# A change to a kernel

A Trainium2 kernel in raw Bass for eight cores. Each change is traced through the code before it is run; then its result is given, and at the end why.

## The inputs

From the reference program:

~~~python
kernel_name = 'mk_perceiver_d1_seqx_r4_2c4d3d'
~~~

The reference program's inputs, by name, type and shape, before any split over the cores:

~~~text
x: float32 [32, 64, 256]
ctx_1024: float32 [32, 1601, 256]
fside_1x16xSxS2_0: float32 [1, 16, 64, 1601]
L0_xattn_wq: float32 [256, 16, 16]
L0_xattn_bq: float32 [16, 16]
L0_xattn_wk: float32 [256, 16, 16]
L0_xattn_bk: float32 [16, 16]
L0_xattn_wv: float32 [256, 16, 16]
L0_xattn_bv: float32 [16, 16]
L0_xattn_wo: float32 [16, 16, 256]
L0_xattn_bo: float32 [256]
L0_attn_Wq: float32 [256, 2048]
L0_attn_Wk: float32 [256, 256]
L0_attn_Wv: float32 [256, 256]
L0_attn_Wg: float32 [256, 96]
L0_attn_Wo: float32 [2048, 256]
L0_ffn_W_router: float32 [256, 8]
L0_ffn_b_router: float32 [8]
L0_ffn_W1: float32 [8, 256, 1024]
L0_ffn_b1: float32 [8, 1024]
L0_ffn_W2: float32 [8, 1024, 256]
L0_ffn_b2: float32 [8, 256]
~~~

## The kernel

This version passes the check below. Parts that the changes do not touch are left out, as marked.

~~~python
from contextlib import ExitStack
import numpy as np
import concourse.bass as bass
from concourse import mybir
F32 = mybir.dt.float32
F32R = mybir.dt.float32r
ALU = mybir.AluOpType
ACT = mybir.ActivationFunctionType
AX = mybir.AxisListType
P = 128
NCORES = 8
B_ALL, LQ, D = 32, 64, 256
B = B_ALL // NCORES
S = 1601
TOK = B * LQ
NT = TOK // P
KC = D // P
# ... lines 18 to 20 left out
H, HD = 16, 16
NPAIR = H // 2
PR = 2 * HD
NR, QR, QS_PARTS = 4, 32, 4
GROUPS = 2 * LQ // QR
ROUNDS = KC * GROUPS
NCHUNK, NROUND = B * KC, B * ROUNDS
SP = S + 1
COLS = [(0, 384), (384, 384), (768, 418), (1186, 416)]
HALVES = [(0, 768), (768, S)]
NCOL = len(COLS)
ST = -(-S // P)
LAST = S - (ST - 1) * P
TB = -(-ST // 2)
KEYS_KEPT, SLOTS, TOTALS = 3, 6, 2 * ROUNDS
SUM_TILES = (range(0, 7), range(7, ST))
PARTS = [(k, slice(*of)) for of in ((0, HALVES[1][0]), (HALVES[1][0], SP)) for k in range(KC)]
FIRST_EVENTS = {0: [("k", 1, 0), ("k", 1, 1), ("v", 0)], 1: [("v", 1), ("v", 2), ("k", 1, 2)], 2: [("k", 1, 3), ("v", 3), ("v", 4)],
                3: [("v", 5), ("v", 6)]}
EVENTS = {4: [("k", 0, 0), ("k", 0, 1), ("v", 0)], 5: [("v", 1)], 6: [("k", 0, 2), ("k", 0, 3)], 7: [("v", 2), ("k", 1, 0), ("k", 1, 1)],
          8: [("k", 1, 2), ("k", 1, 3)], 9: [("v", 3)], 10: [("v", 4)], 11: [("v", 5), ("v", 6)]}
# ... lines 42 to 47 stand in the diff
QC = NH * DH // P
CH = GH // 2
# ... lines 50 to 55 stand in the diff
GATES_AT, MASK_AT = (ROUNDS, 1), (6, 1)
FIRST_SCORES_AT, FIRST_TOPS_AT = {(7, 1): 0, (ROUNDS, 0): 1, (ROUNDS, 3): 2}, {(ROUNDS, 0): 0, (ROUNDS, 1): 1, (ROUNDS, 3): 2}
FIRST_EXPS_AT = {(ROUNDS, 0): [(0, 0), (0, 1)], (ROUNDS, 1): [(1, 0), (1, 1)], (ROUNDS, 3): [(2, 0), (2, 1)]}
FIRST_SCALE_AT = {(ROUNDS, 3): [0, 1]}
FIRST_TURN_AT, FIRST_TURNED_AT = {(ROUNDS, 3): [0, 1]}, {(ROUNDS, 3): [0, 1]}
FIRST = 2
IN_HALVES = (UNITS - 2, UNITS - 1)
FILL_AFTER = {1: [0, 1], 2: [2, 3, 4], 3: [5, 6]}
PROJECTED = max(FILL_AFTER) + 1
FIRST_SUMS_AT, FIRST_NORM_AT, TURN_FIRST_AT, KEEP_FIRST_AT = KV + 2, KV + 3, KV + 4, KV + 5
SUM_STEPS = 2
LN = 3
MASKED = -1.0e30
NE, FF = 8, 1024
FC = FF // P
UPB = FC // 2
# ... lines 72 to 74 left out
        self.at, self.end = at, end
class Phase:
    def __init__(self, sync, gpsimd, tensor, scalar, vector, done=None):
        self.sync, self.gpsimd, self.tensor, self.scalar, self.vector, self.done = sync, gpsimd, tensor, scalar, vector, done or {}
class Shared:
    pass
def in_order(b):
    events = LAST_EVENTS if b == B - 1 else EVENTS
# ... lines 83 to 87 left out
def layer_norm(dve, nc, x_all, stats, mv, std, xn, chain, std_ready):
# ... lines 89 to 95 left out
    dve.wait_ge(std_ready, 1)
    for j in range(NT):
        last = nc.vector.tensor_scalar(xn[:, j, :], x_all[:, j, :], mv[:, j, 0:1], std[:, j:j + 1],
                                       ALU.subtract, ALU.mult)
    return last
def layer_norm_root(pool, nc, std, minus_half, chain, std_ready):
    pool.wait_ge(chain, 2 * NT + 1)
    nc.gpsimd.tensor_tensor(std[:, :], std[:, :], minus_half[:, :], ALU.pow).then_inc(std_ready, 1)
def cross_attention(nc, dram, sb, bank, sem, keep):
    ident, heads, x_all, bo_x = keep.ident, keep.heads, keep.x_all, keep.bo_x
    early, scored, late = keep.early, keep.scored, keep.late
    pair = lambda where, name, shape: [sb(where, name + part, shape, F32R) for part in ("_high", "_low")]
    cT_high = sb(early, "cT_high", [P, KC, SP], F32R)
    low_at = early.at
    cT = [cT_high, sb(early, "cT_low", [P, KC, SP], F32R)]
    raw_c = sb(Region(low_at, early.end), "raw_c", [P, KC, SP])
    wk, wv = pair(early, "wk", [P, KC, D]), pair(early, "wv", [P, KC, D])
    raw_wk, raw_wv = sb(early, "raw_wk", [P, KC, D]), sb(early, "raw_wv", [P, KC, D])
    keep.when_projected = Region(keep.early_again.at, early.at)
    KT = sb(early, "KT", [P, KEYS_KEPT, ST, QS_PARTS, QR])
    keep.when_keys_used, keep.always = Region(keep.when_projected.end, early.at), Region(early.at, early.end)
    bias = sb(scored, "bias", [P, ROUNDS, NR, ST * QR])
    V = [sb(late, f"V{r}", [P, ST, D]) for r in range(2)]
    probs = [sb(late, f"probs{r}", [P, NR, ST * QR]) for r in range(2)]
    PT = sb(late, "PT", [P, SLOTS // 2, 2, NR, ST * QR])
    QM = sb(late, "QM", [P, KC, B, 2, LQ])
    raw_out = [sb(late, f"raw_out{r}", [P, GROUPS, QR]) for r in range(2)]
    by_query = sb(late, "by_query", [P, NPAIR, HD])
    fold, same_query = sb(late, "fold", [P, 2, NR * HD]), sb(late, "same_query", [P, QR])
# ... lines 125 to 131 stand in the diff
    stats, mv, std = sb(late, "q_stats", [P, NT, 6]), sb(late, "q_mv", [P, NT, 2]), sb(late, "q_std", [P, NT])
# ... lines 133 to 140 stand in the diff
    late_loaded, bias_loaded = sem("late_loaded"), [sem(f"bias_loaded{n}") for n in range(ROUNDS)]
    w_step, bq_ready, pads_zeroed = sem("w_step"), sem("bq_ready"), sem("pads_zeroed")
    half_ready, chain, std_ready, normed = sem("half_ready"), sem("q_chain"), sem("q_std_ready"), sem("q_normed")
    xT_filled, xT_kept, q_filled, q_kept = sem("q_xT_filled"), sem("q_xT_kept"), sem("q_filled"), sem("q_kept")
# ... lines 145 to 151 stand in the diff
    def before_projection(b, event):
        return b * EVENTS_OF_BATCH + in_order(b).index(event)
    def projected(b, event):
        return before_projection(b, event) + 1
    def bank_of(b, event):
        return proj_bank[before_projection(b, event) % 2]
    def last_of_half(b, half):
        return max(b * EVENTS_OF_BATCH + n + 1 for n, event in enumerate(in_order(b)) if half_of(event) == half)
    def keys_of(n):
        return KT[:, (n + 1) % KEYS_KEPT, :, :, :]
    def tiles_of(f):
        return range(2 * f, min(2 * f + 2, ST))
    def slot_of(R):
        return R % SLOTS
    def turned_for(n, rows, r, t):
        first = GROUPS * n % SLOTS // 2
        pairs = PT[0:rows, first:first + 2] if first + 2 <= SLOTS // 2 else PT[0:rows, 0:SLOTS // 2:SLOTS // 2 - 1]
        return pairs[:, :, :, r, t * QR:(t + 1) * QR]
    def place_of_group(n, g):
        return g if GROUPS * n % SLOTS // 2 + 2 <= SLOTS // 2 else (g + 2) % GROUPS
    def events_at(R):
        b, s = divmod(R, ROUNDS)
        found = [(0, event) for event in FIRST_EVENTS.get(R, [])]
        for of, at in ((b + 1, s), (b, s + ROUNDS)):
            if 0 < of < B:
                found += [(of, event) for event in (LAST_EVENTS if of == B - 1 else EVENTS).get(at, [])]
        return found
    def sync(sp, meanwhile):
# ... lines 180 to 188 left out
        sp.dma_start(ident[:, :], dram["ident"]).then_inc(ident_loaded, 16)
# ... lines 190 to 193 left out
        sp.dma_start(raw_wv[:, :, :], chunked(dram["wv"])).then_inc(wv_loaded, 16)
        load_bias(1)
        load_bias(2)
        sp.dma_start(bo_x[:, :], dram["bo_x"]).then_inc(bo_loaded, 16)
        sp.dma_start(bv[:, :], dram["bv"]).then_inc(late_loaded, 16)
        sp.dma_start(fold[:, :, :], dram["fold"]).then_inc(late_loaded, 16)
        sp.dma_start(same_query[:, :], dram["same_query"]).then_inc(late_loaded, 16)
        load_bias(3)
        load_bias(4)
        load_context(1, 0)
        load_bias(5)
        load_bias(6)
        load_bias(7)
        load_context(1, 1)
        meanwhile(sp, 1)
        for b in range(2, B):
# ... lines 210 to 216 stand in the diff
            nc.gpsimd.tensor_tensor(cT[1][:, k, cols], raw_c[:, k, cols], cT[0][:, k, cols].bitcast(F32),
                                    ALU.subtract).then_inc(c_ready, 1)
        def context_high(b, i):
            k, cols = PARTS[i]
            pool.wait_ge(c_loaded[i], 16 * (b + 1))
            nc.gpsimd.tensor_copy(cT[0][:, k, cols], raw_c[:, k, cols]).then_inc(c_high[i // KC], 1)
        nc.gpsimd.memset(keep.minus_half[:, :], -0.5).then_inc(half_ready, 1)
        pool.wait_ge(half_ready, 1)
        nc.gpsimd.memset(KT[:, :, ST - 1, :, :], 0.0).then_inc(pads_zeroed, 1)
        layer_norm_root(pool, nc, std, keep.minus_half, chain, std_ready)
        pool.wait_ge(normed, 1)
# ... lines 228 to 238 stand in the diff
            for i, (k, x, y) in enumerate(todo):
                last = nc.tensor.matmul(to, left(k, x), right(k, y), start=(i == 0), stop=(i == len(todo) - 1))
            return last
        def project(b, event):
            n = before_projection(b, event)
            pe.wait_ge(c_ready, 2 * KC * b + KC * (half_of(event) + 1))
            if event[0] == "v" and b == 0:
                pe.wait_ge(w_step, 4)
            if n >= 2:
                pe.wait_ge(p_kept, n - 1)
            to = bank_of(b, event)
            if event[0] == "k":
                c, (at, n) = event[1], COLS[event[2]]
                last = three(to[:, 0:n], lambda k, x: wk[x][:, k, c * P:(c + 1) * P], lambda k, y: cT[y][:, k, at:at + n])
            else:
                for t in tiles_of(event[1]):
                    n = rows_of(t)
                    last = three(to[0:n, (t % 2) * D:(t % 2 + 1) * D],
                                 lambda k, x: cT[x][:, k, t * P:t * P + n], lambda k, y: wv[y][:, k, :])
            last.then_inc(p_filled, 1)
        def score(R):
            n, g = divmod(R, GROUPS)
            b, c = divmod(n, KC)
            h2, at = g // 2, g % 2 * QR
            if R == 0:
                pe.wait_ge(q_kept, 2 * KC)
                pe.wait_ge(pads_zeroed, 1)
            else:
                pe.wait_ge(s_read, NR * R)
            if g == 0:
                pe.wait_ge(p_kept, max(projected(b, ("k", c, j)) for j in range(NCOL)))
            for r in range(NR):
                rows = slice(r * PR, (r + 1) * PR)
                for a in range(QS_PARTS):
# ... lines 273 to 289 stand in the diff
                pe.wait_ge(turned, 2 * GROUPS * (n + 1))
                if n:
                    pe.wait_ge(scaled, n)
                if c == 0 and b:
                    pe.wait_ge(ct_ready, b)
                if c == 0:
                    pe.wait_ge(p_kept, max(projected(b, ("v", f)) for f in range(TB)))
            for t in SUM_TILES[part]:
                rows = rows_of(t)
                for r in range(NR):
                    last = nc.tensor.matmul(out_bank[r * PR:(r + 1) * PR, 0:P], V[b % 2][0:rows, t, (NR * c + r) * PR:(NR * c + r + 1) * PR],
                                            turned_for(n, rows, r, t), start=(t == 0), stop=(t == ST - 1))
            if part == 1:
                last.then_inc(summed, 1)
        def fold_heads(n):
            pe.wait_ge(out_read, n + 1)
            if n == 0:
                pe.wait_ge(late_loaded, 3 * 16)
            for g in range(GROUPS):
                nc.tensor.matmul(out_bank[g * QR:(g + 1) * QR, folded_at], raw_out[n % 2][:, place_of_group(n, g), :],
                                 fold[:, g // 2, :], start=True, stop=True)
            for g in range(GROUPS):
                last = nc.tensor.matmul(out_bank[g * QR:(g + 1) * QR, sums_at], same_query[:, :],
                                        total[:, (GROUPS * n + g) % TOTALS, :], start=True, stop=True)
            last.then_inc(folded, 1)
        def turn_heads(b):
            pe.wait_ge(scaled, KC * (b + 1))
# ... lines 317 to 326 stand in the diff
                turn_heads((n - KC - 1) // KC)
            if R >= NROUND - ROUNDS:
                meanwhile(pe, R - NROUND + ROUNDS, 0)
            for event in events_at(R):
                project(*event)
            if g in (1, 2) and n:
                weigh(n - 1, g - 1)
            if R >= NROUND - ROUNDS:
                meanwhile(pe, R - NROUND + ROUNDS, 1)
        pe.wait_ge(ident_loaded, 16)
        pe.wait_ge(normed, 1)
        for k in range(KC):
            for j in range(NT):
                last = nc.tensor.transpose(out_bank[:, k * TOK + j * P:k * TOK + (j + 1) * P], xn[:, j, k * P:(k + 1) * P], ident[:, :])
        last.then_inc(xT_filled, 1)
        pe.wait_ge(wq_loaded, 16)
        pe.wait_ge(xT_kept, 1)
        for c in range(KC):
            for k in range(KC):
                last = nc.tensor.matmul(small_bank[:, c * TOK:(c + 1) * TOK], wq[:, k, c * P:(c + 1) * P], xnT[:, k, :],
# ... lines 347 to 352 left out
        for R in range(NROUND):
            step(R)
        n = NCHUNK - 1
        meanwhile(pe, ROUNDS, 0)
        weigh(n, 0)
        weigh(n, 1)
        meanwhile(pe, ROUNDS, 1)
        fold_heads(n)
        meanwhile(pe, ROUNDS, 2)
        turn_heads(B - 1)
        meanwhile(pe, ROUNDS, 3)
    def scalar(act, meanwhile):
        def context_high(b, i):
            k, cols = PARTS[i]
            act.wait_ge(c_loaded[i], 16 * (b + 1))
            nc.scalar.copy(cT[0][:, k, cols], raw_c[:, k, cols]).then_inc(c_high[i // KC], 1)
        def keep_projected(b, event):
            act.wait_ge(p_filled, projected(b, event))
            if event[0] == "k":
                c, (at, n) = event[1], COLS[event[2]]
                chunk = KC * b + c
                if chunk >= KEYS_KEPT:
                    act.wait_ge(s_filled, NR * GROUPS * (chunk - KEYS_KEPT + 1))
                else:
                    act.wait_ge(pads_zeroed, 1)
                nc.scalar.activation(keys_of(chunk).rearrange("p t a q -> p (t a q)")[:, at:at + n], bank_of(b, event)[:, 0:n], ACT.Identity,
                                     bias=bk[:, c:c + 1]).then_inc(p_kept, 1)
            else:
                f = event[1]
                n, m = rows_of(2 * f), len(tiles_of(f))
                if b >= 2:
                    act.wait_ge(summed, KC * (b - 1))
                nc.scalar.copy(V[b % 2][0:n, 2 * f:2 * f + m, :],
                               bank_of(b, event)[0:n, 0:m * D].rearrange("p (t c) -> p t c", t=m)).then_inc(p_kept, 1)
# ... lines 387 to 396 stand in the diff
            nc.scalar.activation(probs[R % 2][:, r, :], probs[R % 2][:, r, :], ACT.Exp, bias=neg_max[R % 2][:, r:r + 1],
                                 accum_out=total[:, R % TOTALS, r:r + 1]).then_inc(exp_done, 1)
        def keep_product(n):
            act.wait_ge(summed, n + 1)
            if n >= 2:
                act.wait_ge(folded, n - 1)
            nc.scalar.copy(raw_out[n % 2][:, :, :], out_bank[:, 0:P].rearrange("p (g q) -> p g q", g=GROUPS)).then_inc(out_read, 1)
        def step(R):
            n, g = divmod(R, GROUPS)
# ... lines 406 to 412 stand in the diff
                keep_projected(*event)
            if R >= NROUND - ROUNDS:
                meanwhile(act, R - NROUND + ROUNDS, 0)
            for r in range(NR // 2, NR):
                exponential(R, r)
            for event in todo[1:]:
                keep_projected(*event)
            if R % ROUNDS == HIGH_AT and R // ROUNDS + 1 < B:
                for i in range(KC, 2 * KC):
                    context_high(R // ROUNDS + 1, i)
            if R >= NROUND - ROUNDS:
                meanwhile(act, R - NROUND + ROUNDS, 1)
        act.dma_start(wq[:, :, :], dram["wq"].rearrange("(k p) n -> p k n", p=P)).then_inc(wq_loaded, 16)
        act.dma_start(qmask[:, :], dram["qmask"]).then_inc(q_loaded, 16)
        act.dma_start(bq[:, :], dram["bq"]).then_inc(q_loaded, 16)
        act.dma_start(bk[:, :], dram["bk"]).then_inc(q_loaded, 16)
        act.wait_ge(xT_filled, 1)
        nc.scalar.copy(xnT[:, :, :], out_bank[:, :].rearrange("p (k t) -> p k t", k=KC)).then_inc(xT_kept, 1)
        for i in range(2 * KC):
            context_high(0, i)
# ... lines 433 to 437 left out
                keep_queries(c, h2)
        for event in in_order(0)[:NCOL]:
            keep_projected(0, event)
        for R in range(NROUND):
            step(R)
        meanwhile(act, ROUNDS, 0)
        keep_product(NCHUNK - 1)
        for x in range(1, 4):
            meanwhile(act, ROUNDS, x)
    def vector(dve, meanwhile):
        def logits(R, r):
            if R < ROUNDS and r == 0:
                dve.wait_ge(bias_loaded[R], 16)
            if R >= 2 and r == 0:
                dve.wait_ge(turned, 2 * (R - 1))
            dve.wait_ge(s_filled, NR * R + r + 1)
# ... lines 454 to 463 stand in the diff
            dve.wait_ge(exp_done, NR * R + parts.stop)
            if R >= SLOTS and half == 0:
                dve.wait_ge(summed, (R - SLOTS) // GROUPS + 1)
            nc.vector.transpose(PT[:, slot_of(R) // 2, slot_of(R) % 2, parts, :].rearrange("p r q -> p (r q)"),
                                probs[R % 2][:, parts, :].rearrange("p r q -> p (r q)")).then_inc(turned, 1)
        def scale_heads(n):
            b, c = divmod(n, KC)
            dve.wait_ge(folded, n + 1)
            nc.vector.reciprocal(inverse[:, :], out_bank[:, sums_at]).then_inc(inverted, 1)
            dve.wait_ge(inverted, n + 1)
            if c == 0 and b:
                dve.wait_ge(ct_turned, b)
            nc.vector.tensor_tensor(by_query[:, NR * c:NR * (c + 1), :], out_bank[:, folded_at].rearrange("p (r d) -> p r d", r=NR),
                                    inverse[:, :].rearrange("p (r x) -> p r x", x=1).to_broadcast([P, NR, HD]),
                                    ALU.mult).then_inc(scaled, 1)
        def keep_heads(b):
# ... lines 480 to 482 left out
        def step(R):
            n, g = divmod(R, GROUPS)
            for r in range(NR):
# ... lines 486 to 495 left out
            for x in range(2) if R >= NROUND - ROUNDS else []:
                meanwhile(dve, R - NROUND + ROUNDS, x)
# ... lines 498 to 503 left out
        layer_norm(dve, nc, x_all, stats, mv, std, xn, chain, std_ready).then_inc(normed, 1)
# ... lines 505 to 508 left out
        for i in range(2 * KC):
            k, cols = PARTS[i]
            dve.wait_ge(c_high[i // KC], i % KC + 1)
            nc.vector.tensor_tensor(cT[1][:, k, cols], raw_c[:, k, cols], cT[0][:, k, cols].bitcast(F32),
                                    ALU.subtract).then_inc(c_ready, 1)
        split_weights(wv, raw_wv, wv_loaded, 16, 2)
        for R in range(NROUND):
            step(R)
        turn(NROUND - 1, 0)
        meanwhile(dve, ROUNDS, 0)
        turn(NROUND - 1, 1)
        dve.wait_ge(late_loaded, 3 * 16)
        meanwhile(dve, ROUNDS, 1)
        scale_heads(NCHUNK - 1)
        meanwhile(dve, ROUNDS, 2)
        keep_heads(B - 1)
        meanwhile(dve, ROUNDS, 3)
    done = {"heads": (ct_ready, B), "projected": (p_filled, EVENTS_OF_BATCH * B), "kept": (p_kept, EVENTS_OF_BATCH * B),
            "scored": (s_read, NR * NROUND), "keys": (s_filled, NR * GROUPS * (NCHUNK - 1))}
    return Phase(sync, gpsimd, tensor, scalar, vector, done)
def gated_attention(nc, dram, sb, bank, sem, keep, cross):
    x_all, CT, ident = keep.x_all, keep.heads, keep.ident
    projected, stacked, always, scored = keep.when_projected, keep.when_keys_used, keep.always, keep.scored_again
    where = [projected, scored]
    wo_x, wk = sb(always, "wo_x", [P, KC, D]), sb(projected, "a_wk", [P, KC, KV * 2 * DH])
    wv, wg = sb(projected, "a_wv", [P, KC, KV * DH]), sb(projected, "a_wg", [P, KC, NH * 3])
    wq, wo = sb(projected, "a_wq", [P, KC, NH * DH]), sb(scored, "a_wo", [P, QC, D])
# ... lines 536 to 556 left out
    wo_x_loaded, wo_loaded, mask_ready, zeroed = sem("wo_x_loaded"), sem("wo_loaded"), sem("mask_ready"), sem("a_zeroed")
    h_filled, h_added = sem("h_filled"), sem("h_added")
    chain, std_ready, normed = sem("a_chain"), sem("a_std_ready"), sem("a_normed")
    xT_filled, xT_kept, twice_ready = sem("a_xT_filled"), sem("a_xT_kept"), sem("twice_ready")
    p_filled, kept_act, kept_dve = sem("p_filled"), sem("p_kept_act"), sem("p_kept_dve")
    gate_step, gate_ready = sem("gate_step"), sem("gate_ready")
    s_filled, top_ready, exp_done = sem("a_s_filled"), sem("a_top_ready"), sem("a_exp_done")
# ... lines 564 to 574 left out
    def meanwhile_sync(sp, b):
        chunked = lambda ap: ap.rearrange("(k p) n -> p k n", p=P)
        of_kv, rest = slice(0, GH * DH), slice(GH * DH, NH * DH)
# ... lines 578 to 580 left out
        if b == B - 1:
            sp.wait_ge(*cross["projected"])
            sp.dma_start(wk[:, :, :], chunked(dram["a_wk"])).then_inc(w_loaded, 16)
            sp.dma_start(wq[:, :, of_kv], chunked(dram["a_wq"])[:, :, of_kv]).then_inc(wq_loaded[0], 16)
            sp.dma_start(wg[:, :, :], chunked(dram["a_wg"])).then_inc(w_loaded, 16)
            sp.dma_start(wv[:, :, :], chunked(dram["a_wv"])).then_inc(w_loaded, 16)
            sp.wait_ge(*cross["keys"])
            sp.dma_start(raw_causal[:, :], dram["causal"]).then_inc(late_loaded, 16)
            sp.dma_start(wq[:, :, rest], chunked(dram["a_wq"])[:, :, rest]).then_inc(wq_loaded[1], 16)
            sp.wait_ge(*cross["scored"])
            sp.dma_start(wo[:, :, :], chunked(dram["a_wo"])).then_inc(wo_loaded, 16)
    def zero(pool, j):
        nc.gpsimd.memset(KB[j][:, :, :, :, :], 0.0).then_inc(zeroed, 1)
        nc.gpsimd.memset(VB[j][:, :, :, :, :], 0.0).then_inc(zeroed, 1)
    def twice(pool, j):
        pool.wait_ge(xT_kept, j + 1)
# ... lines 597 to 607 stand in the diff
        twice(pool, 1)
    def heads_out(pe, j):
        if j == 0:
            pe.wait_ge(*cross["kept"])
        pe.wait_ge(wo_x_loaded, 16)
        to = fill_bank[0] if j == 0 else h_bank
        for k in range(KC):
            last = nc.tensor.matmul(to[:, 0:D], CT[:, k, j * P:(j + 1) * P], wo_x[:, k, :], start=(k == 0), stop=(k == KC - 1))
        last.then_inc(h_filled, 1)
    def turn_normed(pe, j):
        pe.wait_ge(normed, j + 1)
        to = fill_bank[1] if j == 0 else h_bank
        for k in range(KC):
            last = nc.tensor.transpose(to[:, D + k * P:D + (k + 1) * P], xn[j][:, k * P:(k + 1) * P], ident[:, :])
        last.then_inc(xT_filled, 1)
    def project(pe, j, n, part):
        kind, i = FILLS[n]
        to = fill_at(j, n)
        if part == 0:
# ... lines 627 to 631 left out
            if kind == "v":
                pe.wait_ge(twice_ready, j + 1)
# ... lines 634 to 652 left out
    def scores(pe, m):
        j, kv = m // KV, m % KV
        if m == 0:
            pe.wait_ge(mask_ready, 2)
            pe.wait_ge(*cross["scored"])
        if m >= 2:
            pe.wait_ge(exp_done, m - 1)
# ... lines 660 to 670 left out
    def turn(pe, m):
        if m >= 2:
            pe.wait_ge(t_kept, m - 1)
        for c in range(CH):
# ... lines 675 to 678 left out
            last = nc.tensor.transpose(turn_bank[m % 2][:, c * P:(c + 1) * P], A[m % RING][:, 2 * c:2 * c + 2, :], ident[:, :])
# ... lines 680 to 702 left out
    def meanwhile_tensor(pe, a, f):
# ... lines 704 to 707 left out
        for n in FILL_AT.get((a, f), []):
            for part in range(2):
                project(pe, 0, n, part)
        for m in FIRST_TURN_AT.get((a, f), []):
# ... lines 712 to 714 left out
    def tensor(pe, meanwhile):
        pe.wait_ge(*cross["heads"])
        heads_out(pe, 1)
        for n in range(1, UNITS + 2):
# ... lines 719 to 730 left out
            for i in FILL_AFTER.get(n, []):
                for part in range(2):
                    project(pe, 1, i, part)
            meanwhile(pe, n)
    def keep_projection(eng, j, n, copy):
# ... lines 736 to 738 left out
        if kind == "q":
            if (j, i) == (0, 0):
                eng.wait_ge(*cross["keys"])
            return copy(QT[j][:, CH * i:CH * (i + 1), :], src[:, :].rearrange("p (c t) -> p c t", c=CH), float(DH) ** -0.5)
        eng.wait_ge(zeroed, 2 * (j + 1))
        for half in range(2):
            rows = slice(half * DH, (half + 1) * DH)
            if kind == "k":
                last = copy(KB[j][rows, :, :, half, :], src[rows, :].rearrange("p (v b s) -> p v b s", v=KV, b=2), 1.0)
            else:
                last = copy(VB[j][rows, :, :, half, :], src[rows, :].rearrange("p (b v d) -> p b v d", b=2, v=KV), 1.0)
# ... lines 750 to 758 left out
    def norm_sums(dve, j):
        if j == 0:
            dve.wait_ge(keep.bo_added, 1)
# ... lines 762 to 769 left out
    def norm_root(pool, j):
        pool.wait_ge(chain, LN * (j + 1))
        nc.gpsimd.tensor_tensor(std[j][:, :], std[j][:, :], keep.minus_half[:, 0:1], ALU.pow).then_inc(std_ready, 1)
    def norm(dve, j):
        dve.wait_ge(std_ready, j + 1)
        nc.vector.tensor_scalar(xn[j][:, :], x_all[:, j, :], mv[j][:, 0:1], std[j][:, :], ALU.subtract, ALU.mult).then_inc(normed, 1)
    def keep_normed(act, j):
        act.wait_ge(xT_filled, j + 1)
        nc.scalar.copy(xnT[j][:, :, :], (fill_bank[1] if j == 0 else h_bank)[:, D:2 * D].rearrange("p (k t) -> p k t", k=KC)).then_inc(xT_kept, 1)
# ... lines 779 to 788 left out
    def tops(dve, m):
        r = m % RING
        dve.wait_ge(s_filled, m + 1)
        if m >= RING:
            dve.wait_ge(exp_done, m - RING + 1)
        nc.vector.tensor_reduce(neg_top[r][:, :], score_bank[m % 2][:, :].rearrange("p (h s) -> p h s", h=GH),
                                AX.X, ALU.max, negate=True).then_inc(top_ready, 1)
    def exponentials(act, m, part):
# ... lines 797 to 804 left out
        if part == 1:
            last.then_inc(exp_done, 1)
        elif m in IN_HALVES:
            last.then_inc(exp_half, 1)
    def scale(dve, m, part=None):
        r, j, kv = m % RING, m // KV, m % KV
        heads_from, n = ((part or 0) * CH, GH if part is None else CH)
        before = SUM_STEPS * (m + len([u for u in IN_HALVES if u < m]) + (part or 0))
# ... lines 813 to 815 left out
        else:
            dve.wait_ge(exp_done, m + 1)
# ... lines 818 to 830 left out
    def keep_turned(act, m):
# ... lines 832 to 834 left out
        nc.scalar.copy(AT[m % 2][:, :, :, :], turn_bank[m % 2][:, :].rearrange("p (c b t) -> p c b t", c=CH, b=2)).then_inc(t_kept, 1)
    def keep_out(act, m):
# ... lines 837 to 839 left out
        nc.scalar.copy(OT[m % 2][:, :, :, :].rearrange("p c b t -> p b c t"),
# ... lines 841 to 844 left out
    def meanwhile_vector(dve, a, f):
# ... lines 846 to 849 left out
        for n in KEEP_AT.get((a, f), []):
# ... lines 851 to 854 left out
        if (a, f) == MASK_AT:
            dve.wait_ge(late_loaded, 2 * 16)
            nc.vector.tensor_copy(causal[:, :], raw_causal[:, :]).then_inc(mask_ready, 1)
            nc.vector.tensor_copy(ident_r[:, :], ident[:, :]).then_inc(mask_ready, 1)
        for m in FIRST_SCALE_AT.get((a, f), []):
# ... lines 860 to 862 left out
    def vector(dve, meanwhile):
        norm_sums(dve, 1)
        norm(dve, 1)
        for n in range(1, UNITS + 2):
# ... lines 867 to 879 left out
            for i in FILL_AFTER.get(n, []):
# ... lines 881 to 884 left out
            meanwhile(dve, n)
        add_out(dve, 1)
    def meanwhile_scalar(act, a, f):
        if (a, f) == KEEP_NORMED_AT:
            keep_normed(act, 0)
        for n in KEEP_AT.get((a, f), []):
            if FILLS[n] in ON_ACT:
                keep_on_scalar(act, 0, n)
        for m in FIRST_TURNED_AT.get((a, f), []):
            keep_turned(act, m)
        for m, part in FIRST_EXPS_AT.get((a, f), []):
            exponentials(act, m, part)
    def scalar(act, meanwhile):
        for n in range(1, UNITS + 2):
            if FIRST <= n < UNITS:
                keep_turned(act, n)
            if PROJECTED <= n and n + 2 < UNITS:
                exponentials(act, n + 2, 0)
            if n <= UNITS:
                keep_out(act, n - 1)
            if n == 1:
                keep_normed(act, 1)
            if n + 2 < UNITS:
                for part in range(1 if PROJECTED <= n else 0, 2):
                    exponentials(act, n + 2, part)
            for i in FILL_AFTER.get(n, []):
# ... lines 911 to 917 stand in the diff
    first_at, rest, small = keep.late_again, keep.scored_last, keep.small
    raw_w1, raw_w2 = [sb(first_at, "raw_w1_0", [P, KC, FF])], [sb(first_at, "raw_w2_0", [P, FC, D])]
    w1 = [pair(first_at, f"w1_{r}", [P, KC, FF]) for r in range(2)]
    w2 = [pair(first_at, "w2_0", [P, FC, D]), pair(keep.early_last, "w2_1", [P, FC, D])]
    raw_w1.append(sb(keep.early_last, "raw_w1_1", [P, KC, FF]))
    raw_w2.append(sb(keep.early_last, "raw_w2_1", [P, FC, D]))
    b1, b2 = sb(small, "b1", [P, NE, FC]), sb(rest, "b2", [P, NE, D])
    wr, br, which = sb(small, "wr", [P, KC, NE]), sb(small, "br", [P, NE]), sb(small, "which", [P, NE])
    stats = [sb(small, f"f_stats{j}", [P, 6]) for j in range(NT)]
    mv, std = [sb(small, f"f_mv{j}", [P, 2]) for j in range(NT)], [sb(small, f"f_std{j}", [P, 1]) for j in range(NT)]
    logit, best = sb(small, "logit", [P, NT, NE]), sb(small, "best", [P, NT, NE])
    place = sb(small, "place", [P, NT, NE], mybir.dt.uint32)
    placef = sb(small, "placef", [P, NT, NE])
    first, second = sb(small, "first", [P, NT, NE]), sb(small, "second", [P, NT, NE])
    total, share = sb(small, "f_total", [P, NT]), sb(small, "share", [P, NE * NT])
    beside = small
# ... lines 934 to 942 left out
    chain, std_ready, normed = sem("f_chain"), sem("f_std_ready"), sem("f_normed")
# ... lines 944 to 947 left out
    x_all, ident = keep.x_all, keep.ident
# ... lines 949 to 956 left out
    def sync(sp):
# ... lines 958 to 963 left out
        sp.wait_ge(*cross["heads"])
# ... lines 965 to 998 left out
    def norm_root(pool, j):
        pool.wait_ge(chain, LN * (j + 1))
        nc.gpsimd.tensor_tensor(std[j][:, :], std[j][:, :], keep.minus_half[:, 0:1], ALU.pow).then_inc(std_ready, 1)
    def norm(dve, j):
        dve.wait_ge(std_ready, j + 1)
# ... lines 1004 to 1006 left out
    def turn_normed(pe, j):
        pe.wait_ge(normed, j + 1)
        for k in range(KC):
            nc.tensor.transpose(turned(j, k), xn[:, j, k * P:(k + 1) * P], ident[:, :]).then_inc(xT_filled, 1)
    def keep_whole(act, j):
        for k in range(KC):
            act.wait_ge(xT_filled, KC * j + k + 1)
            nc.scalar.copy(of_tile(xnT, j, k), turned(j, k)).then_inc(xT_kept, 1)
    def keep_high(act, j):
        for k in range(KC):
            nc.scalar.copy(of_tile(allT[0], j, k), turned(j, k)).then_inc(xT_high, 1)
# ... lines 1018 to 1021 left out
    def meanwhile_tensor(pe, n):
        if n == TURN_FIRST_AT:
            turn_normed(pe, 0)
    def meanwhile_scalar(act, n):
        if n == KEEP_FIRST_AT:
            keep_whole(act, 0)
            keep_high(act, 0)
            weights_high(act, nc.scalar.copy, 1, 0)
    def meanwhile_vector(dve, n):
# ... lines 1031 to 1036 left out
    def gpsimd(pool):
        norm_root(pool, 0)
        norm_root(pool, 1)
# ... lines 1040 to 1110 left out
    def weights_high(eng, copy, e, n):
# ... lines 1112 to 1114 left out
        copy(ws[n][e % 2][0][:, :, :], raws[n][e % 2][:, :, :]).then_inc(w_high[n], 1)
    def scalar(act):
# ... lines 1117 to 1142 left out
        weights_high(act, nc.scalar.copy, 2, 0)
        for e in range(1, NE):
            relu(e)
            if e + 2 < NE:
                weights_high(act, nc.scalar.copy, e + 2, 0)
# ... lines 1148 to 1158 left out
        at = 1 + 2 * NT
# ... lines 1160 to 1218 left out
    return Phase(sync, gpsimd, tensor, scalar, vector), Phase(None, None, meanwhile_tensor, meanwhile_scalar, meanwhile_vector)
def build_program(nc, dram, out):
    with ExitStack() as ctx:
        SIZE = nc.sbuf_bytes_remaining() if callable(nc.sbuf_bytes_remaining) else nc.sbuf_bytes_remaining
        SIZE = SIZE // 128 * 128 - 256
# ... lines 1224 to 1227 left out
        def sb(where, name, shape, dt=F32):
            size = -(-4 * int(np.prod(shape[1:])) // 32) * 32
            assert where.at + size <= where.end, (name, where.at + size - where.end)
            tensor = nc.alloc_sbuf_tensor_at(name, shape, dt, offset=where.at)
            where.at += size
            return tensor
# ... lines 1234 to 1237 left out
        late = region(scored.end, base + SIZE - scored.end)
        at = lambda r, skip=0: region(r.at + skip, r.end - r.at - skip)
        keep = Shared()
        keep.early, keep.scored, keep.late = early, scored, late
        keep.early_again, keep.scored_again = at(early), at(scored)
        keep.early_last, keep.scored_last, keep.late_again, keep.small = at(early), at(scored), at(late), at(late, WEIGHTS)
        keep.ident, keep.heads = sb(kept, "ident", [P, P]), sb(kept, "heads", [P, KC, TOK])
        keep.minus_half = sb(kept, "minus_half", [P, NT])
        keep.x_all, keep.bo_x = sb(kept, "x_all", [P, NT, D]), sb(kept, "bo_x", [P, D])
        V1 = late.at + 4 * ST * D
        keep.starting = region(V1, 4 * ST * D)
        bank = [ctx.enter_context(nc.psum_tensor(f"bank{n}", [P, BANK], F32)) for n in range(8)]
        sem = lambda name: ctx.enter_context(nc.semaphore(name))
        keep.bo_added = sem("bo_added")
        cross = cross_attention(nc, dram, sb, bank, sem, keep)
        gated, meanwhile = gated_attention(nc, dram, sb, bank, sem, keep, cross.done)
        ffn, between = experts(nc, dram, out, sb, bank, sem, keep, cross.done, gated.done)
        block = ctx.enter_context(nc.Block())
        @block.sync
        def _(sp):
            cross.sync(sp, meanwhile.sync)
# ... lines 1259 to 1265 stand in the diff
        def _(pe):
            cross.tensor(pe, meanwhile.tensor)
            gated.tensor(pe, between.tensor)
            ffn.tensor(pe)
        @block.scalar
        def _(act):
            cross.scalar(act, meanwhile.scalar)
            gated.scalar(act, between.scalar)
            ffn.scalar(act)
        @block.vector
        def _(dve):
            cross.vector(dve, meanwhile.vector)
            gated.vector(dve, between.vector)
            ffn.vector(dve)
SPLIT = ("x", "ctxT")
def laid_out(inputs):
# ... lines 1282 to 1287 left out
    r = {
# ... lines 1289 to 1291 left out
        .reshape(KC, NR, 2, LQ // QR, QR, ST, QS_PARTS, QR).transpose(0, 2, 3, 6, 4, 1, 5, 7).reshape(ROUNDS, P, NR, ST * QR),
# ... lines 1293 to 1297 left out
        "bv": a["L0_xattn_bv"].reshape(NPAIR, 2, HD).transpose(0, 2, 1).reshape(P, 2),
        "wo_x": a["L0_xattn_wo"].reshape(NPAIR, 2, HD, D).transpose(1, 0, 2, 3).reshape(D, D),
# ... lines 1300 to 1311 left out
        "fold": ((row[:, None, None] // HD % 2 == np.arange(2)[None, :, None])
                 & (row[:, None, None] // PR * HD + row[:, None, None] % HD == np.arange(NR * HD)[None, None, :])).astype(f),
        "same_query": (row[:, None] % QR == np.arange(QR)[None, :]).astype(f),
        "qmask": np.where(row[:, None] // HD % 2 == np.arange(2)[None, :], f(HD ** -0.5), f(0)),
        "ident": np.eye(P, dtype=f),
# ... lines 1317 to 1321 left out
def kernel(**inputs):
# ... lines 1323 to 1328 left out
    dram = {name: nc.dram_tensor("in_" + name, of_core(name, 0).shape, mybir.dt.from_np(v.dtype), kind="ExternalInput").ap()
# ... lines 1330 to 1334 left out
    return np.concatenate([r["out"].reshape(B, LQ, D) for r in result.results])
~~~

## The check

Each version is built for the chip and then run in the instruction-level simulator with its race detector on. The run must end, and the outputs must be finite and agree with the reference within bounds. A version can fail by a data race, a semaphore race, a deadlock, NaN or inf, wrong values, a read of memory that it has not written, or a refusal by the build. The simulator fills memory that was never written with NaN and refuses most reads of bytes that still belong to an earlier tile.

## Change 1, to the kernel above

~~~diff
--- before.py
+++ after.py
@@ -42,6 +42,8 @@
 LAST_EVENTS = {4: [("k", 0, 0), ("k", 0, 1), ("v", 0)], 5: [("v", 1), ("v", 2)], 6: [("k", 0, 2), ("k", 0, 3)],
                7: [("k", 1, 0), ("k", 1, 1), ("k", 1, 2)], 8: [("k", 1, 3), ("v", 3), ("v", 4)], 9: [("v", 5)], 10: [("v", 6)]}
 HIGH_AT = 4
+FIRST_SPLITS = {(3, 1): ["high0", "high1", "low0"], (4, 1): ["low1"], (5, 1): ["low2", "low3"]}
+SPLITS = {(0, 1): ["high0", "high1"], (1, 1): ["low0"], (2, 1): ["low1"], (5, 0): ["low2"], (5, 1): ["low3"]}
 EVENTS_OF_BATCH = KC * NCOL + TB
 NH, KV, DH = 32, 4, 64
 GH = NH // KV
@@ -50,6 +52,7 @@
 UNITS = NT * KV
 RING = 4
 HEADS_OUT_AT, NORM_SUMS_AT, NORM_AT = (3, 1), (4, 0), (5, 0)
+ZERO_AT, ROOT_AT, TWICE_AT = (3, 1), (5, 0), (6, 1)
 TURN_NORMED_AT, KEEP_NORMED_AT = (5, 1), (5, 1)
 FILL_AT = {(6, 0): [0], (6, 1): [1], (7, 0): [2, 3], (7, 1): [4, 5], (ROUNDS, 1): [6]}
 KEEP_AT = {(6, 1): [0], (7, 0): [1, 2], (7, 1): [3, 4], (ROUNDS, 1): [5], (ROUNDS, 2): [6]}
@@ -125,7 +128,8 @@
     qmask, bk, bv, bq = sb(late, "qmask", [P, 2]), sb(late, "bk", [P, KC]), sb(late, "bv", [P, 2]), sb(late, "bq", [P, KC])
     bqm = sb(late, "bqm", [P, KC, 2])
     top = [sb(late, f"top{r}", [P, NR]) for r in range(2)]
-    neg_row = [sb(late, f"neg_row{r}", [P, QR]) for r in range(2)]
+    by_quarter = [sb(late, f"by_quarter{r}", [QR, QS_PARTS, NR]) for r in range(2)]
+    neg_row = [sb(late, f"neg_row{r}", [QR, NR]) for r in range(2)]
     neg_max = [sb(late, f"neg_max{r}", [P, NR]) for r in range(2)]
     total = sb(late, "total", [P, TOTALS, NR])
     inverse = sb(late, "inverse", [P, NR])
@@ -133,8 +137,7 @@
     wq = sb(keep.starting, "wq", [P, KC, D])
     xn, xnT = sb(keep.starting, "q_xn", [P, NT, D]), sb(keep.starting, "q_xnT", [P, KC, TOK])
     score_bank, proj_bank, out_bank, small_bank = bank[0:4], bank[4:6], bank[6], bank[7]
-    folded_at, sums_at, tops_at = slice(P, P + NR * HD), slice(P + NR * HD, P + NR * HD + NR), slice(0, P)
-    spread_at = [slice(P + NR * r, P + NR * (r + 1)) for r in range(2)]
+    folded_at, sums_at = slice(P, P + NR * HD), slice(P + NR * HD, P + NR * HD + NR)
     heads_at = slice(BANK - P, BANK)
     wk_loaded, wv_loaded, x_loaded, wq_loaded = sem("wk_loaded"), sem("wv_loaded"), sem("x_loaded"), sem("wq_loaded")
     ident_loaded, q_loaded, bo_loaded = sem("ident_loaded"), sem("q_loaded"), sem("bo_loaded")
@@ -145,7 +148,7 @@
     c_loaded, c_high, c_ready = [sem(f"c_loaded{i}") for i in range(2 * KC)], [sem(f"c_high{i}") for i in range(2)], sem("c_ready")
     p_filled, p_kept = sem("c_projected"), sem("c_projection_kept")
     s_filled, s_read = sem("s_filled"), sem("s_read")
-    tops_turned, neg_ready, neg_spread, neg_kept = sem("tops_turned"), sem("neg_ready"), sem("neg_spread"), sem("neg_kept")
+    tops_moved, neg_ready, neg_spread = sem("tops_moved"), sem("neg_ready"), sem("neg_spread")
     exp_done, turned = sem("exp_done"), sem("turned")
     summed, out_read, folded, inverted, scaled = sem("summed"), sem("out_read"), sem("folded"), sem("inverted"), sem("scaled")
     ct_turned, ct_ready = sem("ct_turned"), sem("ct_ready")
@@ -210,7 +213,7 @@
             for half in range(2):
                 load_context(b, half)
             meanwhile(sp, b)
-    def gpsimd(pool):
+    def gpsimd(pool, meanwhile):
         def context_low(b, i):
             k, cols = PARTS[i]
             pool.wait_ge(c_high[i // KC], KC * b + i % KC + 1)
@@ -228,11 +231,46 @@
         pool.wait_ge(bo_loaded, 16)
         nc.gpsimd.tensor_tensor(x_all[:, :, :], x_all[:, :, :],
                                 bo_x[:, :].rearrange("p (a n) -> p a n", a=1).to_broadcast([P, NT, D]), ALU.add).then_inc(keep.bo_added, 1)
-        for b in range(1, B):
-            for i in range(KC):
+        def move_tops(R):
+            pool.wait_ge(s_read, NR * (R + 1))
+            if R >= 2:
+                pool.wait_ge(neg_ready, R - 1)
+            for a in range(QS_PARTS):
+                if a:
+                    pool.wait_ge(tops_moved, QS_PARTS * R + a)
+                nc.gpsimd.tensor_copy(by_quarter[R % 2][:, a, :], top[R % 2][a * QR:(a + 1) * QR, :]).then_inc(tops_moved, 1)
+        def spread_tops(R):
+            pool.wait_ge(neg_ready, R + 1)
+            pool.wait_ge(tops_moved, QS_PARTS * (R + 1))
+            if R >= 2:
+                pool.wait_ge(exp_done, NR * (R - 1))
+            for a in range(QS_PARTS):
+                if a:
+                    pool.wait_ge(neg_spread, QS_PARTS * R + a)
+                nc.gpsimd.tensor_copy(neg_max[R % 2][a * QR:(a + 1) * QR, :], neg_row[R % 2][:, :]).then_inc(neg_spread, 1)
+        def split_context(b, what):
+            i = int(what[-1])
+            if what[:-1] == "high":
                 context_high(b, i)
-            for i in range(2 * KC):
+                pool.wait_ge(c_high[i // KC], KC * b + i % KC + 1)
+            else:
                 context_low(b, i)
+                pool.wait_ge(c_ready, 2 * KC * b + i + 1)
+        pool.wait_ge(keep.bo_added, 1)
+        for R in range(NROUND):
+            b, s = divmod(R, ROUNDS)
+            splits = {} if b == B - 1 else SPLITS if b else FIRST_SPLITS
+            for what in splits.get((s, 0), []):
+                split_context(b + 1, what)
+            if b == B - 1:
+                meanwhile(pool, s, 0)
+            move_tops(R)
+            spread_tops(R)
+            pool.wait_ge(neg_spread, QS_PARTS * (R + 1))
+            for what in splits.get((s, 1), []):
+                split_context(b + 1, what)
+            if b == B - 1:
+                meanwhile(pool, s, 1)
     def tensor(pe, meanwhile):
         def three(to, left, right):
             todo = [(k, x, y) for k in range(KC) for x, y in ((0, 0), (0, 1), (1, 0))]
@@ -273,17 +311,6 @@
                     last = nc.tensor.matmul(score_bank[r][a * QR:(a + 1) * QR, 0:ST * QR], QM[rows, c, b, h2, at:at + QR],
                                             keys_of(n)[rows, :, a, :], start=True, stop=True)
                 last.then_inc(s_filled, 1)
-        def turn_tops(R):
-            pe.wait_ge(s_read, NR * (R + 1))
-            if R:
-                pe.wait_ge(neg_kept, R)
-            nc.tensor.matmul(small_bank[0:NR, tops_at], top[R % 2][:, :], ident[:, :], start=True, stop=True).then_inc(tops_turned, 1)
-        def spread_tops(R):
-            pe.wait_ge(neg_ready, R + 1)
-            for a in range(QS_PARTS):
-                last = nc.tensor.matmul(small_bank[a * QR:(a + 1) * QR, spread_at[R % 2]], neg_row[R % 2][0:NR, :],
-                                        ident[0:NR, 0:NR], start=True, stop=True)
-            last.then_inc(neg_spread, 1)
         def weigh(n, part):
             b, c = divmod(n, KC)
             if part == 0:
@@ -317,10 +344,8 @@
             nc.tensor.transpose(out_bank[:, heads_at], by_query[:, :, :], ident[:, :]).then_inc(ct_turned, 1)
         def step(R):
             n, g = divmod(R, GROUPS)
-            turn_tops(R)
             if R + 1 < NROUND:
                 score(R + 1)
-            spread_tops(R)
             if g == 3 and n:
                 fold_heads(n - 1)
             if g == 0 and n > KC and n % KC == 1:
@@ -387,10 +412,8 @@
         def keep_queries(c, h2):
             nc.scalar.activation(QM[:, c, :, h2, :], small_bank[:, c * TOK:(c + 1) * TOK].rearrange("p (b q) -> p b q", b=B), ACT.Identity,
                                  bias=bqm[:, c, h2:h2 + 1], scale=qmask[:, h2:h2 + 1]).then_inc(q_kept, 1)
-        def keep_spread(R):
-            act.wait_ge(neg_spread, R + 1)
-            nc.scalar.copy(neg_max[R % 2][:, :], small_bank[:, spread_at[R % 2]]).then_inc(neg_kept, 1)
-            act.wait_ge(neg_kept, R + 1)
+        def wait_largest(R):
+            act.wait_ge(neg_spread, QS_PARTS * (R + 1))
             if R >= TOTALS:
                 act.wait_ge(folded, (R - TOTALS) // GROUPS + 1)
         def exponential(R, r):
@@ -406,7 +429,7 @@
             todo = events_at(R)
             if g == 3 and n:
                 keep_product(n - 1)
-            keep_spread(R)
+            wait_largest(R)
             for r in range(NR // 2):
                 exponential(R, r)
             for event in todo[:1]:
@@ -454,10 +477,10 @@
             nc.vector.tensor_tensor_reduce(probs[R % 2][:, r, :], score_bank[r][:, 0:ST * QR], bias[:, R % ROUNDS, r, :], 1.0, LOWEST,
                                            ALU.add, ALU.max, top[R % 2][:, r:r + 1]).then_inc(s_read, 1)
         def largest(R):
-            dve.wait_ge(tops_turned, R + 1)
+            dve.wait_ge(tops_moved, QS_PARTS * (R + 1))
             if R >= 2:
-                dve.wait_ge(neg_spread, R - 1)
-            nc.vector.tensor_reduce(neg_row[R % 2][0:NR, :], small_bank[0:NR, tops_at].rearrange("p (a q) -> p q a", a=QS_PARTS),
+                dve.wait_ge(neg_spread, QS_PARTS * (R - 1))
+            nc.vector.tensor_reduce(neg_row[R % 2][:, :], by_quarter[R % 2][:, :, :].rearrange("q a r -> q r a"),
                                     AX.X, ALU.max, negate=True).then_inc(neg_ready, 1)
         def turn(R, half):
             parts = slice(half * NR // 2, (half + 1) * NR // 2)
@@ -597,11 +620,18 @@
         for half in range(2):
             last = nc.gpsimd.tensor_copy(xn_twice[j][:, :, :, half, :], xnT[j][:, :, :].rearrange("p k (b s) -> p k b s", s=LQ))
         last.then_inc(twice_ready, 1)
+    def meanwhile_gpsimd(pool, a, f):
+        if (a, f) == ZERO_AT:
+            pool.wait_ge(*cross["projected"])
+            zero(pool, 0)
+            pool.wait_ge(zeroed, 2)
+        if (a, f) == ROOT_AT:
+            norm_root(pool, 0)
+            pool.wait_ge(std_ready, 1)
+        if (a, f) == TWICE_AT:
+            twice(pool, 0)
+            pool.wait_ge(twice_ready, 1)
     def gpsimd(pool):
-        pool.wait_ge(*cross["projected"])
-        norm_root(pool, 0)
-        zero(pool, 0)
-        twice(pool, 0)
         pool.wait_ge(*cross["scored"])
         zero(pool, 1)
         norm_root(pool, 1)
@@ -911,7 +941,7 @@
                 if FILLS[i] in ON_ACT:
                     keep_on_scalar(act, 1, i)
             meanwhile(act, n)
-    meanwhile = Phase(meanwhile_sync, None, meanwhile_tensor, meanwhile_scalar, meanwhile_vector)
+    meanwhile = Phase(meanwhile_sync, meanwhile_gpsimd, meanwhile_tensor, meanwhile_scalar, meanwhile_vector)
     return Phase(None, gpsimd, tensor, scalar, vector, {"added": (w_added, NT), "first_tile": (o_filled, KV)}), meanwhile
 def experts(nc, dram, out, sb, bank, sem, keep, cross, gated):
     pair = lambda where, name, shape: [sb(where, name + part, shape, F32R) for part in ("_high", "_low")]
@@ -1259,7 +1289,7 @@
             ffn.sync(sp)
         @block.gpsimd
         def _(pool):
-            cross.gpsimd(pool)
+            cross.gpsimd(pool, meanwhile.gpsimd)
             gated.gpsimd(pool)
             ffn.gpsimd(pool)
         @block.tensor
~~~

### Trace

1. The diff in order.
- `FIRST_SPLITS`, `SPLITS`: the Pool's context splitting is spread over rounds.
- `ZERO_AT, ROOT_AT, TWICE_AT`: rounds for gated Pool work.
- `by_quarter` [32,4,4] x2 added, `neg_row` becomes [32,4].
- `tops_at`, `spread_at` go, with their use of `small_bank`.
- `tops_turned`, `neg_kept` go, `tops_moved` comes.
- Pool: `move_tops`, `spread_tops`, `split_context` and a loop over rounds.
- PE: `turn_tops` and `spread_tops` removed.
- ACT: `keep_spread` becomes `wait_largest`.
- DVE: `largest` reads `by_quarter`.
- Gated: `meanwhile_gpsimd`, with its Phase entry and its call.

2. Constants: KC=2, GROUPS=4, ROUNDS=8, NROUND=32, NR=4, TB=7, EVENTS_OF_BATCH=15. Late space per partition: two `neg_row` were 256 bytes. Now 2*32 + 2*64 = 192, so it shrinks. V0 and V1 are allocated earlier in `late`, so `keep.starting` still matches. One semaphore fewer.

3. Values. Old: top was turned to [r, a*32+q], reduced over a and negated, then written to partitions a*32+q, column r. New: `by_quarter[q,a,r] = top[a*32+q, r]`. The view "q a r -> q r a" reduces over a into `neg_row[q,r]`, and four copies put it at `neg_max[a*32+q, r]`. All 128 partitions and 4 columns are written. The result is the same.

4. Are the operands legal? The Pool copies are SBUF to SBUF, 32 partitions, starting at 0/32/64/96, with dim 0 stepping one row. Nothing is in PSUM. Input and output start on different partitions. The Trainium skill warns that a Pool instruction may read partitions another core wrote and needs a semaphore wait for it, so such reads do occur. Here the sources come from DVE behind `s_read` and `neg_ready`. Pool copies within a group are also separated by waits. The DVE reduce has input and output on partitions 0 to 31.

5. Buffer reuse, by rounds.
- R=0: `move_tops` waits s_read 4. `largest(0)` waits tops_moved 4. `spread_tops(0)` waits neg_ready 1. ACT waits neg_spread 4.
- R=2: by_quarter[0] is rewritten after neg_ready 1, when largest(0) is done. neg_row[0] is rewritten after neg_spread 4, when spread(0) is done. neg_max[0] is rewritten after exp_done 4, when exponentials(0) are done.
- R=31: waits are s_read 128, neg_ready 30 then 32, tops_moved 128, exp_done 120. Final neg_spread is 128.
- Is `top[R%2]` overwritten by logits(R) while the Pool still reads it? logits(R) waits turned 2(R-1). That follows exp_done of R-2, which follows neg_spread 4(R-1), issued after tops_moved 4(R-1) was waited for. Ordered.

6. What did PE lose? `turn_tops` waited for s_read 4(R+1); score(R+1) waits for the same value. The last round has no score, but gated `scores` with m=0 waits for `cross["scored"]`. The neg_ready and neg_kept waits also went. For out_bank: `weigh` waits for turned, scaled n, and ct_ready when c=0; `fold_heads` waits for out_read; `turn_heads` waits for scaled. proj_bank is covered by p_kept n-1, KT by p_kept and by ACT's s_filled wait. small_bank's early reader is covered by q_kept 4 in score(0). In the gated part, fill_bank[0] from heads_out is reused after `turn_normed`, which waited for normed. The waits at the start of gated `project` are in lines left out; no printed line shows a missing order.

7. Context splitting. Can the Pool block a round that its own wait needs? c_high[0] gets 2 from ACT for batch 0, then only Pool increments; c_high[1] gets only ACT's. c_ready is 4 from DVE, then Pool's.
- Batch 0: half 0 ends at PE step 1 (("v",2)), half 1 at step 3. Pool R=3 after its spread does high0, high1, low0: c_ready 5. R=4 phase 1 does low1: 6. PE project(1,("k",0,0)) at step 4 waits for exactly 2*2*1+2 = 6, after score(5). Pool's spread(4) needs logits(4), fed by score(4) from PE step 3. No cycle.
- low2 at (5,1) needs ACT's context_high of i=2 at the end of ACT step 4. That step needs neg_spread 20 and PE's three events; both precede Pool round 5's splits. low3 gives c_ready 8, needed at PE step 6 by ("k",0,2).

8. Middle batch, b=1. high0 and high1 at R=8 need load_context(2,0), hence half 0 of batch 1, whose last events are at key 7, R=7. low0 at R=9 and low1 at R=10 come before PE step 12. (5,0) puts low2 before move_tops(13), so largest(13) now hangs on ACT's end of step 12. Does ACT step 12 need DVE beyond largest(13)? It needs exp(12), behind spread(12), and events of PE step 12. PE's `turn_heads(0)` there waits scaled 2. DVE's step order is left out. But the passing code had PE's step 13 feed tops_turned 14 to largest(13), after PE step 12 ended, so nothing PE step 12 needed could lie behind largest(13). The c_loaded[2] load needs batch 1's half 1, finished at key 11, R=11. ACT's key slot for chunk 4 needs s_filled 32, rounds 0 to 7; V needs summed 2, from R=10. No cycle. b=2 repeats it: batch 3's c_ready 14 at R=18 before PE step 20, and 16 at R=21 before step 22, where LAST_EVENTS first uses half 1. The lines of load_context itself are left out; its calls are unchanged.

9. Does the split overwrite data still in use? raw_c and cT_low share addresses, so the load itself must follow the projections of that half. The split runs after c_loaded, and the added self-waits only tighten it.

10. Last batch on the Pool.
- (3,1), R=27: projected is p_filled 60, reached at key 10, R=26. KB[0] and VB[0] are cleared after the same wait as before; zeroed reaches 2.
- (5,0), R=29: norm_root(0) waits chain 3, from DVE's norm_sums at (4,0), round 28. That follows PE's heads_out at the end of step 27. It needs no Pool work of round 29. DVE's norm at (5,0) then gets std_ready 1.
- (6,1), R=30: twice waits xT_kept 1, from ACT (5,1) after PE's turn_normed (5,1).

11. Suspicion: a "v" fill on PE at (6,0) or (6,1) waits twice_ready 1, while Pool reaches it only after spread_tops(30). FILLS is left out. spread(30) needs largest(30) and logits(30), fed by score(30) in PE step 29, and exp_done 116, rounds to 28. PE step 30 is not needed by these. Could a DVE keep at (6,1) stand in front of largest(30)? For a DVE-kept fill, the old PE `spread_tops(30)` waited neg_ready 31 before filling, so that placing would already have deadlocked. Closed.

12. Reuse by experts. Its sync waits for ct_ready 4. That follows all turned, exp_done and neg_spread 128, so the Pool copies on `top`, `by_quarter`, `neg_row` and `neg_max` are over. After the loop Pool waits for scored, then zero(1) brings zeroed to 4. `std_ready`, `zeroed` and `twice_ready` are gated names in scope; `cross.gpsimd` receives `meanwhile.gpsimd`.

13. Weighing. No fault was found. The riskiest new link is low2 in front of move_tops(8b+5); it is closed by ACT's `context_high` at HIGH_AT=4, which needs only Pool round 8b+4. The riskiest new data access is the Pool's write of neg_max, closed by `pool.wait_ge(exp_done, NR * (R - 1))`. Remaining doubt is in left-out waits of DVE's step and gated `project`. The forecast is a pass.

Verdict before the run: it passes the check (chance of passing: 86 in 100).

### Result

The version passed the check. It also gave the right result on a Trainium2 chip.

## Why change 1 passed

A near version failed with a data race:

~~~text
RaceCondition: Serialization hazard (Pool instruction with Q7 core 2 reading SBUF partitions 32-47 then Pool instruction with Q7 core 0 reading SBUF partitions 32-47): the earlier instruction is Pool instruction #9 and engine Pool is only synchronized with Pool instructions through #8 when the current instruction issues; two Q7 cores both reading, or both writing, the same 16 SBUF partitions at the same time can corrupt data and hang the Pool engine (seen on trn2 hardware). Make the Pool engine wait for the earlier instruction's completion before it issues the current one.
Earlier instruction:
[cut]
~~~

From that version to this one (the hunks that bear on the fault; 5 others are left out):

~~~diff
--- before.py
+++ after.py
@@ -236,13 +237,25 @@
                 pool.wait_ge(neg_ready, R - 1)
             for a in range(QS_PARTS):
+                if a:
+                    pool.wait_ge(tops_moved, QS_PARTS * R + a)
                 nc.gpsimd.tensor_copy(by_quarter[R % 2][:, a, :], top[R % 2][a * QR:(a + 1) * QR, :]).then_inc(tops_moved, 1)
         def spread_tops(R):
             pool.wait_ge(neg_ready, R + 1)
+            pool.wait_ge(tops_moved, QS_PARTS * (R + 1))
             if R >= 2:
                 pool.wait_ge(exp_done, NR * (R - 1))
             for a in range(QS_PARTS):
+                if a:
+                    pool.wait_ge(neg_spread, QS_PARTS * R + a)
                 nc.gpsimd.tensor_copy(neg_max[R % 2][a * QR:(a + 1) * QR, :], neg_row[R % 2][:, :]).then_inc(neg_spread, 1)
         def split_context(b, what):
-            (context_high if what[:-1] == "high" else context_low)(b, int(what[-1]))
+            i = int(what[-1])
+            if what[:-1] == "high":
+                context_high(b, i)
+                pool.wait_ge(c_high[i // KC], KC * b + i % KC + 1)
+            else:
+                context_low(b, i)
+                pool.wait_ge(c_ready, 2 * KC * b + i + 1)
+        pool.wait_ge(keep.bo_added, 1)
         for R in range(NROUND):
             b, s = divmod(R, ROUNDS)
@@ -250,8 +263,13 @@
             for what in splits.get((s, 0), []):
                 split_context(b + 1, what)
+            if b == B - 1:
+                meanwhile(pool, s, 0)
             move_tops(R)
             spread_tops(R)
+            pool.wait_ge(neg_spread, QS_PARTS * (R + 1))
             for what in splits.get((s, 1), []):
                 split_context(b + 1, what)
+            if b == B - 1:
+                meanwhile(pool, s, 1)
     def tensor(pe, meanwhile):
         def three(to, left, right):
~~~

The danger is Pool against Pool. `move_tops` reads `top[R % 2][a * QR:(a + 1) * QR, :]` from partitions 0, 32, 64 and 96. The Q7 cores are counted from an operand's start partition. For a source starting at 32, core 0 therefore reads 32-47, which core 2 reads in any Pool instruction whose source starts at 0 and covers at least 48 partitions. The message gives the rule: two cores must not both read, or both write, the same 16 partitions at once. The cure is a wait for the earlier instruction's completion.

In the near version nothing made the Pool wait for the instruction before these copies. The message names core 2, then core 0, on 32-47. The earlier instruction is likely the 128-partition add into `x_all`, and the later one the a=1 copy of `move_tops(0)`; the text naming both is cut. The passing version adds `pool.wait_ge(keep.bo_added, 1)` before the loop.

It also adds `pool.wait_ge(tops_moved, QS_PARTS * R + a)` and its `neg_spread` twin between copies. `pool.wait_ge(neg_spread, QS_PARTS * (R + 1))` follows each spread, and each split waits on its own `c_high` or `c_ready`. Shifted copies and full-width instructions therefore do not overlap. The kernel before the change had no such copy in its printed Pool code.

The trace in hindsight. The forecast was right, but its reasons close the real risk only partly. Step 4 noted "Pool copies within a group are also separated by waits", and step 9 called the split's self-waits something that "only tighten it". Neither step names the hazard of two cores reading the same partitions, nor the `bo_added` wait. Step 13 put the main data risk at the write of `neg_max`.

Step 4 is false in "Input and output start on different partitions": at a=0 both start at partition 0, and only a=1, 2 and 3 differ.

The other counts hold on recount. The pass settles, for the simulator, the doubts over DVE's step order and `FILLS`, on which steps 8 and 11 rested. The correct chip result is a separate observation.

To carry over. When Pool copies with start partitions other than 0 are put among full-width Pool instructions, map each operand's cores from its own start partition.
